# A change to a kernel

A Trainium2 kernel in Tile. Each change is traced through the code before it is run; then its result is given, and at the end why.

## The inputs

The reference program's inputs, by name, type and shape:

~~~text
x: float32 [16, 512, 512]
ctx_768: float32 [16, 120, 384]
g_xattn: float32 [1]
g_ffn: float32 [1]
L0_xattn_Wq: float32 [512, 512]
L0_xattn_bq: float32 [512]
L0_xattn_Wk: float32 [384, 512]
L0_xattn_bk: float32 [512]
L0_xattn_Wv: float32 [384, 512]
L0_xattn_bv: float32 [512]
L0_xattn_Wo: float32 [512, 512]
L0_xattn_bo: float32 [512]
L0_ffn_weight_q: int8 [512, 512]
L0_ffn_weight_scale: float32 [512]
L0_ffn_bias: float32 [512]
~~~

## The kernel

This version passes the check below.

~~~python
from contextlib import ExitStack
import concourse.bass as bass
import concourse.tile as tile
from concourse import mybir, bass_isa
from concourse.masks import make_identity
from concourse._compat import with_exitstack
FP = mybir.dt.float32
HP = mybir.dt.float16
I8 = mybir.dt.int8
I32 = mybir.dt.int32
AF = mybir.ActivationFunctionType
ALU = mybir.AluOpType
AX = mybir.AxisListType
PSUM = bass.MemoryType.PSUM
B, S, D, DC, KV = 16, 512, 512, 384, 120
NS = S // 128
NJ = 4
NG = 4
CQ = D // 128
CK = DC // 128
MAGIC = 12582912.0
PERIOD = 44.0
XBUFS = 5
QSBUFS = 4
XQ_SHARED = False
MSH = 2.0 ** -15
EXPMASK = 0x7F800000
@with_exitstack
def flamingo(ctx, tc, x, y, g_x, g_f, Wq, bq, Wk, bk, Wv, bv, Wo, bo, w8, wsc, fb, out):
    nc = tc.nc
    act, dve, pool, pe, sp = nc.scalar, nc.vector, nc.gpsimd, nc.tensor, nc.sync
    cp = ctx.enter_context(tc.tile_pool(name="const", bufs=1))
    xp = ctx.enter_context(tc.tile_pool(name="xp", bufs=XBUFS))
    fp = ctx.enter_context(tc.tile_pool(name="fp", bufs=2))
    ffp = ctx.enter_context(tc.tile_pool(name="ffp", bufs=4))
    hp = ctx.enter_context(tc.tile_pool(name="hp", bufs=1))
    qsp = ctx.enter_context(tc.tile_pool(name="qsp", bufs=QSBUFS))
    pp = ctx.enter_context(tc.tile_pool(name="pp", bufs=4))
    op = ctx.enter_context(tc.tile_pool(name="op", bufs=4))
    sm = ctx.enter_context(tc.tile_pool(name="sm", bufs=3))
    ps_s = ctx.enter_context(tc.tile_pool(name="ps_s", bufs=1, space=PSUM))
    ps_o = ctx.enter_context(tc.tile_pool(name="ps_o", bufs=1, space=PSUM))
    ps_g = ctx.enter_context(tc.tile_pool(name="ps_g", bufs=4, space=PSUM))
    x_v = x.rearrange("b (p s) d -> b p s d", s=NS)
    o_v = out.rearrange("b (p s) d -> b p s d", s=NS)
    xt = {}
    def load_x(b):
        xt[b] = xp.tile([128, NS, D], FP, tag="x", name=f"x{b}")
        sp.dma_start(out=xt[b], in_=x_v[b])
    load_x(0)
    wf_q = [pp.tile([128, 2, D], FP, tag="P", name=f"wfq{i}") for i in range(2)]
    for i in range(2):
        act.dma_start(out=wf_q[i], in_=Wq[256 * i : 256 * i + 256, :].rearrange("(c p) n -> p c n", p=128))
    bias3 = cp.tile([128, 3, NJ], FP)
    for i, v in enumerate((bq, bk, bv)):
        act.dma_start(out=bias3[:, i, :], in_=v.rearrange("(j p) -> p j", p=128))
    gates = cp.tile([128, 2], FP)
    act.dma_start(out=gates[:, 0:1], in_=g_x.partition_broadcast(128))
    act.dma_start(out=gates[:, 1:2], in_=g_f.partition_broadcast(128))
    tg = cp.tile([128, 2], FP)
    act.activation(tg, gates, AF.Tanh)
    mhalf = cp.tile([128, NS], FP)
    pool.memset(mhalf, -0.5)
    magic = cp.tile([128, 1], FP)
    pool.memset(magic, MAGIC)
    ident = cp.tile([128, 128], HP)
    make_identity(nc, ident)
    sel = cp.tile([KV, NG, 32], FP)
    pool.memset(sel, 0.0)
    for g in range(NG):
        pool.memset(sel[:, g].rearrange("p (a b) -> p a b", b=NG)[:, :, g : g + 1], 1.0)
    ks = [cp.tile([97, NG, NJ, KV], HP, name=f"ks{i}") for i in range(2)]
    kd = cp.tile([128, NJ, NG, KV], HP)
    pool.memset(kd, 0.0)
    yhl = cp.tile([128, 2, DC], HP)
    for i in range(2):
        pool.memset(ks[i][96:97], -(2.0 ** 15))
    pool.memset(yhl, 0.0)
    stat = cp.tile([128, 8], FP)
    sall = cp.tile([128, 8], FP)
    part = cp.tile([128, 8], FP)
    def amax(dst, src, ax):
        dve.tensor_reduce(dst, src, ax, ALU.max, apply_absolute_value=True)
    for i in range(2):
        amax(part[:, i : i + 1], wf_q[i], AX.XY)
    dve.tensor_tensor(stat[:, 0:1], part[:, 0:1], part[:, 1:2], ALU.max)
    amax(stat[:, 1:2], bias3[:, 0, :], AX.X)
    pool.partition_all_reduce(sall[:, 0:2], stat[:, 0:2], 128, bass_isa.ReduceOp.max)
    def pow2(dst, src):
        dve.tensor_scalar(dst, src, 1e-12, None, ALU.max)
        dve.tensor_single_scalar(dst.bitcast(I32), dst.bitcast(I32), EXPMASK, ALU.bitwise_and)
    tq = cp.tile([128, 1], FP)
    dve.scalar_tensor_tensor(tq, sall[:, 1:2], 1.0 / 512, sall[:, 0:1], ALU.mult, ALU.add)
    p_q = cp.tile([128, 1], FP)
    pow2(p_q, tq)
    s_q = cp.tile([128, 1], FP)
    dve.reciprocal(s_q, p_q)
    dve.tensor_scalar(s_q, s_q, 8.0, None, ALU.mult)
    bq4 = cp.tile([128, NJ], FP)
    dve.tensor_scalar(bq4, bias3[:, 0, :], s_q, 4.0, ALU.mult, ALU.mult)
    w_q = cp.tile([128, 2, CQ, D], HP)
    w_k = cp.tile([128, 2, CK, D], HP)
    w_v = cp.tile([128, 2, CK, D], HP)
    w_o = cp.tile([128, 2, CQ, D], HP)
    def split(wt, c0, n, src, s):
        act.activation(wt[:, 0, c0 : c0 + n, :], src, AF.Copy, scale=s)
        dve.scalar_tensor_tensor(
            wt[:, 1, c0 : c0 + n, :], src, s, wt[:, 0, c0 : c0 + n, :], ALU.mult, ALU.subtract
        )
    for i in range(2):
        split(w_q, 2 * i, 2, wf_q[i], s_q)
    y_f = y.rearrange("b k d -> (b k d)").rearrange("(p f) -> p f", p=128)
    NYF = B * KV * DC // 128
    yp = cp.tile([128, 6], FP)
    for i in range(6):
        yt = qsp.tile([128, NYF // 6], FP, tag="qs", name=f"ys{i}")
        sp.dma_start(out=yt, in_=y_f[:, i * (NYF // 6) : (i + 1) * (NYF // 6)])
        amax(yp[:, i : i + 1], yt, AX.X)
    amax(stat[:, 7:8], yp, AX.X)
    def load_k(w, nm):
        ts = [pp.tile([128, 2, D], FP, tag="P", name=f"wf{nm}{i}") for i in range(2)]
        act.dma_start(out=ts[0], in_=w[0:256, :].rearrange("(c p) n -> p c n", p=128))
        act.dma_start(out=ts[1][:, 0:1, :], in_=w[256:384, :].rearrange("(c p) n -> p c n", p=128))
        return ts
    wf_k = load_k(Wk, "k")
    wf_v = load_k(Wv, "v")
    for i, ts in ((2, wf_k), (4, wf_v)):
        amax(part[:, i : i + 1], ts[0], AX.XY)
        amax(part[:, i + 1 : i + 2], ts[1][:, 0, :], AX.X)
        dve.tensor_tensor(stat[:, i : i + 1], part[:, i : i + 1], part[:, i + 1 : i + 2], ALU.max)
    amax(stat[:, 3:4], bias3[:, 1, :], AX.X)
    amax(stat[:, 5:6], bias3[:, 2, :], AX.X)
    wf_o = [hp.tile([128, 2, D], FP, tag=t, name=f"wfo{i}") for i, t in enumerate(("oh", "ol"))]
    for j in range(NJ):
        for i in range(2):
            act.dma_start(
                out=wf_o[i][32 * j : 32 * j + 32],
                in_=Wo[128 * j + 64 * i : 128 * j + 64 * i + 64, :].rearrange("(g d) n -> d g n", d=32),
            )
    for i in range(2):
        amax(part[:, i : i + 1], wf_o[i], AX.XY)
    dve.tensor_tensor(stat[:, 6:7], part[:, 0:1], part[:, 1:2], ALU.max)
    pool.partition_all_reduce(sall[:, 2:8], stat[:, 2:8], 128, bass_isa.ReduceOp.max)
    pv = cp.tile([128, 6], FP)
    dve.tensor_scalar(pv[:, 0:1], sall[:, 2:3], 1e-12, None, ALU.max)
    dve.tensor_scalar(pv[:, 1:2], sall[:, 4:5], 1e-12, None, ALU.max)
    dve.tensor_scalar(pv[:, 2:4], sall[:, 6:8], 1e-12, None, ALU.max)
    ay = cp.tile([128, 1], FP)
    dve.tensor_scalar(ay, sall[:, 7:8], float(DC), None, ALU.mult)
    dve.scalar_tensor_tensor(pv[:, 4:5], sall[:, 2:3], ay, sall[:, 3:4], ALU.mult, ALU.add)
    dve.scalar_tensor_tensor(pv[:, 5:6], sall[:, 4:5], ay, sall[:, 5:6], ALU.mult, ALU.add)
    pow2(pv, pv)
    iv = cp.tile([128, 6], FP)
    dve.reciprocal(iv, pv)
    s8 = cp.tile([128, 4], FP)
    dve.tensor_scalar(s8, iv[:, 0:4], 8.0, None, ALU.mult)
    s_y = s8[:, 3:4]
    py64 = cp.tile([128, 1], FP)
    dve.tensor_scalar(py64, pv[:, 3:4], 1.0 / 64, None, ALU.mult)
    s_k = cp.tile([128, 1], FP)
    dve.tensor_scalar(s_k, iv[:, 4:5], 2.0 ** 9, None, ALU.mult)
    c_k = cp.tile([128, 1], FP)
    dve.scalar_tensor_tensor(c_k, pv[:, 0:1], py64, s_k, ALU.mult, ALU.mult)
    c_v = cp.tile([128, 1], FP)
    dve.tensor_tensor(c_v, pv[:, 1:2], py64, ALU.mult)
    bks = cp.tile([128, NJ], FP)
    dve.tensor_scalar(bks, bias3[:, 1, :], s_k, None, ALU.mult)
    s_o = cp.tile([128, 1], FP)
    dve.tensor_scalar(s_o, iv[:, 5:6], 2.0 ** 13, None, ALU.mult)
    c_o = cp.tile([128, 1], FP)
    dve.scalar_tensor_tensor(c_o, pv[:, 5:6], 2.0 ** -16, pv[:, 2:3], ALU.mult, ALU.mult)
    dve.tensor_tensor(c_o, c_o, tg[:, 0:1], ALU.mult)
    e_s = cp.tile([128, 1], FP)
    dve.scalar_tensor_tensor(e_s, pv[:, 4:5], (32.0 ** -0.5) / (32.0 * 512.0), p_q, ALU.mult, ALU.mult)
    split(w_k, 0, 2, wf_k[0], s8[:, 0:1])
    split(w_k, 2, 1, wf_k[1][:, 0:1, :], s8[:, 0:1])
    split(w_v, 0, 2, wf_v[0], s8[:, 1:2])
    split(w_v, 2, 1, wf_v[1][:, 0:1, :], s8[:, 1:2])
    for i in range(2):
        split(w_o, 2 * i, 2, wf_o[i], s8[:, 2:3])
    bvb = cp.tile([KV, D], FP)
    act.dma_start(out=bvb, in_=bv.partition_broadcast(KV))
    bob = cp.tile([128, D], FP)
    act.dma_start(out=bob, in_=bo.partition_broadcast(128))
    wsg = cp.tile([128, D], FP)
    act.dma_start(out=wsg, in_=wsc.partition_broadcast(128))
    fbb = cp.tile([128, D], FP)
    act.dma_start(out=fbb, in_=fb.partition_broadcast(128))
    dve.tensor_scalar(bob, bob, tg[:, 0:1], None, ALU.mult)
    dve.tensor_scalar(wsg, wsg, tg[:, 1:2], None, ALU.mult)
    dve.tensor_scalar(fbb, fbb, tg[:, 1:2], None, ALU.mult)
    w8t = pp.tile([128, CQ * D // 4], I32, tag="P", name="w8t")
    act.dma_start(out=w8t.rearrange("p (c n) -> p c n", c=CQ), in_=w8.rearrange("(c p) n -> p c n", p=128))
    w8h = pp.tile([128, CQ * D], HP, tag="P", name="w8h")
    pool.tensor_copy(w8h, w8t.bitcast(I8))
    w_f = cp.tile([128, CQ * CQ, 128], HP)
    sp.dma_start_transpose(w_f, w8h)
    w_fv = w_f.rearrange("p (o i) n -> p i o n", i=CQ)
    plan = []
    def at(t, f, *args):
        plan.append((t, len(plan), f, args))
    def rstd_of(mv, tagp):
        ve = sm.tile([128, NS], FP, tag=tagp + "ve", name="ve")
        pool.tensor_scalar(ve, mv[:, :, 1], 1e-5, None, ALU.add)
        r0 = sm.tile([128, NS], FP, tag=tagp + "r0", name="r0")
        pool.tensor_tensor(r0, ve, mhalf, ALU.pow)
        t = sm.tile([128, NS], FP, tag=tagp + "t", name="t")
        pool.tensor_tensor(t, r0, r0, ALU.mult)
        pool.tensor_tensor(t, t, ve, ALU.mult)
        pool.tensor_scalar(t, t, -0.5, 1.5, ALU.mult, ALU.add)
        return r0, t
    xT, V, QS, qhl, OT = {}, {}, {}, {}, {}
    def plan_A(b, T):
        box = {}
        def stats(s):
            if s == 0:
                box["st"] = sm.tile([128, NS, 6], FP, tag="st1", name="st1")
                box["mv"] = sm.tile([128, NS, 2], FP, tag="mv1", name="mv1")
            dve.bn_stats(box["st"][:, s, :], xt[b][:, s, :])
            dve.bn_aggr(box["mv"][:, s, :], box["st"][:, s, :])
        def scal1():
            box["rt"] = rstd_of(box["mv"], "a")
        def scal2():
            box["r4"] = sm.tile([128, NS], FP, tag="r4", name="r4")
            dve.scalar_tensor_tensor(box["r4"], box["rt"][0], 4.0, box["rt"][1], ALU.mult, ALU.mult)
        def norm(s):
            box["xf", s] = ffp.tile([128, D], FP, tag="f", name="xf")
            dve.tensor_scalar(
                box["xf", s], xt[b][:, s, :], box["mv"][:, s, 0:1], box["r4"][:, s : s + 1],
                ALU.subtract, ALU.mult,
            )
        def high(s):
            if s == 0:
                box["xh"] = hp.tile([128, NS, D], HP, tag="xh", name="xh")
            act.activation(box["xh"][:, s, :], box["xf", s], AF.Copy)
        def low(s):
            if s == 0:
                box["xl"] = hp.tile([128, NS, D], HP, tag="xl", name="xl")
            pool.tensor_tensor(box["xl"][:, s, :], box["xf", s], box["xh"][:, s, :], ALU.subtract)
        def addb(s):
            pool.tensor_tensor(xt[b][:, s, :], xt[b][:, s, :], bob, ALU.add)
        def tr(i):
            t = hp.tile([128, NS * CQ, 128], HP, tag=f"xT{i}", name=f"xT{i}")
            sp.dma_start_transpose(t, box[("xh", "xl")[i]].rearrange("p s d -> p (s d)"))
            xT[b, i] = t.rearrange("d (s c) p -> d c s p", c=CQ)
        if b:
            at(T - 66, load_x, b)
        for s in range(NS):
            at(T - 60 + s, stats, s)
        at(T - 55.9, scal1)
        at(T - 54.5, scal2)
        for s in range(NS):
            at(T - 54 + 2.5 * s, norm, s)
            at(T - 53.4 + 2.5 * s, high, s)
            at(T - 52.7 + 2.5 * s, low, s)
            at(T - 22 + 3 * s, addb, s)
        at(T - 44.5, tr, 0)
        at(T - 43.5, tr, 1)
    def plan_K(b, T):
        i = b % 2
        box = {}
        def ld():
            box["y"] = hp.tile([KV, DC], FP, tag="y", name="yt")
            sp.dma_start(out=box["y"], in_=y[b])
        def yhigh():
            act.activation(yhl[0:KV, 0, :], box["y"], AF.Copy, scale=s_y[0:KV])
        def ylow():
            dve.scalar_tensor_tensor(
                yhl[0:KV, 1, :], box["y"], s_y[0:KV], yhl[0:KV, 0, :], ALU.mult, ALU.subtract
            )
        def tr():
            box["yT"] = hp.tile([128, 2, CK, 128], HP, tag="yT", name="yT")
            sp.dma_start_transpose(
                box["yT"].rearrange("d h c p -> d (h c) p"), yhl.rearrange("p h d -> p (h d)")
            )
        def kproj():
            yT = box["yT"]
            pk = ps_g.tile([128, NJ, KV], FP, tag="g", name="pk")
            for j in range(NJ):
                n = 0
                for c in range(CK):
                    for (wi, yi) in ((0, 0), (0, 1), (1, 0)):
                        pe.matmul(
                            pk[:, j, :], w_k[:, wi, c, 128 * j : 128 * j + 128], yT[:, yi, c, 0:KV],
                            start=n == 0, stop=n == 3 * CK - 1,
                        )
                        n += 1
            box["pk"] = pk
        def kfull():
            box["kf"] = hp.tile([128, NJ, KV], FP, tag="kf", name="kf")
            dve.scalar_tensor_tensor(
                box["kf"], box["pk"], c_k, bks.unsqueeze(2).to_broadcast([128, NJ, KV]),
                ALU.mult, ALU.add,
            )
        def khigh():
            box["kh"] = hp.tile([128, NJ, KV], HP, tag="kh", name="kh")
            act.activation(box["kh"], box["kf"], AF.Copy)
        def klow():
            box["kl"] = hp.tile([128, NJ, KV], HP, tag="kl", name="kl")
            pool.tensor_tensor(box["kl"], box["kf"], box["kh"], ALU.subtract)
        def dkd(g):
            r = slice(32 * g, 32 * g + 32)
            sp.dma_start(out=kd[r, :, g, :], in_=box["kh"][r])
        def dks(g):
            r = slice(32 * g, 32 * g + 32)
            sp.dma_start(out=ks[i][0:32, g], in_=box["kh"][r])
            sp.dma_start(out=ks[i][32:64, g], in_=box["kh"][r])
            sp.dma_start(out=ks[i][64:96, g], in_=box["kl"][r])
        def vproj():
            yT = box["yT"]
            box["pv"] = pvv = ps_g.tile([KV, D], FP, tag="g", name="pvv")
            n = 0
            for c in range(CK):
                for (yi, wi) in ((0, 0), (0, 1), (1, 0)):
                    pe.matmul(
                        pvv, yT[:, yi, c, 0:KV], w_v[:, wi, c, :], start=n == 0, stop=n == 3 * CK - 1
                    )
                    n += 1
        def vfull():
            V[b] = fp.tile([KV, D], FP, tag="V", name="V")
            dve.scalar_tensor_tensor(V[b], box["pv"], c_v[0:KV], bvb, ALU.mult, ALU.add)
        at(T - 72, ld)
        at(T - 58, yhigh)
        at(T - 57, ylow)
        at(T - 56, tr)
        at(T - 52, kproj)
        at(T - 49.8, kfull)
        at(T - 49, khigh)
        at(T - 48.4, klow)
        for g in range(NG):
            at(T - 48.3 + 0.7 * g, dkd, g)
            at(T - 42 + 2 * g, dks, g)
        at(T - 14, vproj)
        at(T - 11.5, vfull)
    def plan_Q(b, T):
        box = {}
        def proj(j):
            box["p", j] = pq = ps_g.tile([128, S], FP, tag="g", name="pq")
            n = 0
            for c in range(CQ):
                for (wi, xi) in ((0, 0), (0, 1), (1, 0)):
                    pe.matmul(
                        pq.rearrange("p (s t) -> p s t", t=128),
                        w_q[:, wi, c, 128 * j : 128 * j + 128], xT[b, xi][:, c],
                        start=n == 0, stop=n == 3 * CQ - 1,
                    )
                    n += 1
        def high(j):
            if j == 0:
                qhl[b] = fp.tile([128, NJ, S], HP, tag="qh", name="qh")
            act.activation(qhl[b][:, j, :], box["p", j], AF.Identity, bias=bq4[:, j : j + 1])
        def low(j):
            if j == 0:
                box["ql"] = hp.tile([128, NJ, S], HP, tag="xl", name="ql")
            dve.scalar_tensor_tensor(
                box["ql"][:, j, :], box["p", j], bq4[:, j : j + 1], qhl[b][:, j, :],
                ALU.add, ALU.subtract,
            )
        def stack(g):
            t = qsp.tile([97, NJ, S], HP, tag="qs", name=f"qs{b}_{g}")
            QS[b, g] = t
            r = slice(32 * g, 32 * g + 32)
            sp.dma_start(out=t[0:32], in_=qhl[b][r])
            sp.dma_start(out=t[32:64], in_=box["ql"][r])
            sp.dma_start(out=t[64:96], in_=qhl[b][r])
        def mx(j, s):
            box["m", j, s] = pm = ps_g.tile([128, NG, KV], FP, tag="g", name="pm")
            pe.matmul(pm, qhl[b][:, j, 128 * s : 128 * s + 128], kd[:, j], start=True, stop=True)
        def red(j, s):
            if j == 0 and s == 0:
                box["M"] = sm.tile([128, NS, NG, NJ], FP, tag="M", name="M")
            dve.tensor_reduce(box["M"][:, s, :, j], box["m", j, s], AX.X, ALU.max)
        def mh():
            box["Mh"] = sm.tile([128, NS, NG * NJ], HP, tag="Mh", name="Mh")
            dve.tensor_scalar(box["Mh"], box["M"].rearrange("p s g j -> p s (g j)"), MSH, None, ALU.mult)
        def mt():
            box["pmt"] = pmt = ps_g.tile([16, S], FP, tag="g", name="pmt")
            for s in range(NS):
                pe.matmul(pmt[:, 128 * s : 128 * s + 128], box["Mh"][:, s, :], ident, start=True, stop=True)
        def me():
            box["mT"] = hp.tile([16, S], HP, tag="mT", name="mT")
            act.activation(box["mT"], box["pmt"], AF.Copy)
        def row(g):
            sp.dma_start(out=QS[b, g][96:97], in_=box["mT"][4 * g : 4 * g + 4, :])
        for j in range(NJ):
            t = T - 40 + 6.5 * j
            at(t, proj, j)
            at(t + 2.8, high, j)
            at(t + 3.5, low, j)
            for s in range(NS):
                at(t + 4 + 1.4 * s, mx, j, s)
                at(t + 4.4 + 1.4 * s, red, j, s)
        for g in range(NG):
            at(T - 16.3 + 2 * g, stack, g)
            at(T - 8.3 + 0.7 * g, row, g)
        at(T - 11.4, mh)
        at(T - 11.0, mt)
        at(T - 10.5, me)
    def plan_D(b, T):
        i = b % 2
        box = {}
        P = {}
        def sc(g, h):
            box["s", g, h] = pss = ps_s.tile([KV, 2, S], FP, tag="s", name="pss")
            for k in range(2):
                j = 2 * h + k
                pe.matmul(pss[:, k, :], ks[i][:, g, j, :], QS[b, g][:, j, :], start=True, stop=True)
        def ex(g, h):
            P[g, h] = pp.tile([KV, 2, S], FP, tag="P", name="P")
            act.activation(P[g, h], box["s", g, h], AF.Exp, scale=e_s[0:KV])
        def av(g):
            if g == 0:
                box["den"] = ps_o.tile([128, S], FP, tag="den", name="den")
            box["o"] = po = ps_o.tile([128, S], FP, tag="o", name="po")
            for j in range(NJ):
                r = slice(32 * j, 32 * j + 32)
                pe.matmul(po[r], V[b][:, 128 * j + 32 * g : 128 * j + 32 * g + 32],
                          P[g, j // 2][:, j % 2, :], start=True, stop=True, tile_position=(0, 32 * j))
            for j in range(NJ):
                r = slice(32 * j, 32 * j + 32)
                pe.matmul(box["den"][r], sel[:, g, :], P[g, j // 2][:, j % 2, :],
                          start=g == 0, stop=g == NG - 1, tile_position=(0, 32 * j))
        def ev(g):
            box["u", g] = op.tile([128, S], FP, tag="ou", name="ou")
            act.activation(box["u", g], box["o"], AF.Copy, scale=s_o)
        def rec():
            box["rc"] = hp.tile([128, S], FP, tag="rc", name="rc")
            dve.reciprocal(box["rc"], box["den"])
        def shuf(g):
            box["R", g] = ffp.tile([128, D], FP, tag="f", name="R")
            dve.stream_shuffle(box["R", g], box["rc"], [g] * 32)
        def mul(g):
            pool.tensor_tensor(box["u", g], box["u", g], box["R", g], ALU.mult)
        def high(g):
            if g == 0:
                OT[b, 0] = hp.tile([128, NG, S], HP, tag="oh", name="oh")
            act.activation(OT[b, 0][:, g, :], box["u", g], AF.Copy)
        def low(g):
            if g == 0:
                OT[b, 1] = hp.tile([128, NG, S], HP, tag="ol", name="ol")
            pool.tensor_tensor(OT[b, 1][:, g, :], box["u", g], OT[b, 0][:, g, :], ALU.subtract)
        for g in range(NG):
            for h in range(2):
                t = T + 5.5 * (2 * g + h)
                at(t, sc, g, h)
                at(t + 0.6, ex, g, h)
            at(T + 5.5 * (2 * g + 1) + 2.6, av, g)
            at(T + 5.5 * (2 * g + 1) + 4.7, ev, g)
            at(T + 46.8 + 2.0 * g, shuf, g)
            at(T + 47.5 + 2.5 * g, mul, g)
            at(T + 48.9 + 2.5 * g, high, g)
            at(T + 50.1 + 2.5 * g, low, g)
        at(T + 43.3, rec)
    def plan_W(b, T):
        box = {}
        def wo(s):
            box["w", s] = pw = ps_g.tile([128, D], FP, tag="g", name="pw")
            n = 0
            for g in range(NG):
                for (oi, wi) in ((0, 0), (0, 1), (1, 0)):
                    pe.matmul(pw, OT[b, oi][:, g, 128 * s : 128 * s + 128], w_o[:, wi, g, :],
                              start=n == 0, stop=n == 3 * NG - 1)
                    n += 1
        def res(s):
            x1 = xt[b][:, s, :]
            dve.scalar_tensor_tensor(x1, box["w", s], c_o, x1, ALU.mult, ALU.add)
            if s == 0:
                for k, n in (("st", 6), ("mv", 2)):
                    box[k] = sm.tile([128, NS, n], FP, tag=k + "2", name=k)
                for k in ("am", "nm"):
                    box[k] = sm.tile([128, NS], FP, tag=k, name=k)
            dve.bn_stats(box["st"][:, s, :], x1)
            dve.bn_aggr(box["mv"][:, s, :], box["st"][:, s, :])
        def neg(s):
            pool.tensor_scalar(box["nm"][:, s : s + 1], box["mv"][:, s, 0:1], -1.0, None, ALU.mult)
        def cen(s):
            if s == 0:
                box["xc"] = hp.tile([128, NS, D], FP, tag="xc", name="xc")
            act.activation(box["xc"][:, s, :], xt[b][:, s, :], AF.Identity, bias=box["nm"][:, s : s + 1])
        def mxa(s):
            amax(box["am"][:, s : s + 1], box["xc"][:, s, :], AX.X)
        def addb(s):
            pool.tensor_tensor(xt[b][:, s, :], xt[b][:, s, :], fbb, ALU.add)
        def scal1():
            r0, t = rstd_of(box["mv"], "w")
            box["r"] = sm.tile([128, NS], FP, tag="r2", name="r2")
            pool.tensor_tensor(box["r"], r0, t, ALU.mult)
        def scal2():
            a = sm.tile([128, NS], FP, tag="a2", name="a2")
            dve.tensor_tensor(a, box["am"], box["r"], ALU.mult)
            dve.tensor_scalar(a, a, 1e-6, None, ALU.max)
            box["xs"] = sm.tile([128, NS], FP, tag="xs", name="xs")
            pool.tensor_scalar(box["xs"], a, 1.0 / 127.0, None, ALU.mult)
            ra = sm.tile([128, NS], FP, tag="ra", name="ra")
            dve.reciprocal(ra, a)
            box["qs"] = sm.tile([128, NS], FP, tag="qsc", name="qsc")
            dve.scalar_tensor_tensor(box["qs"], ra, 127.0, box["r"], ALU.mult, ALU.mult)
        def quant(s):
            xc = box["xc"]
            act.activation(xc[:, s, :], xc[:, s, :], AF.Identity, bias=magic, scale=box["qs"][:, s : s + 1])
        def integ(s):
            if s == 0:
                box["q"] = hp.tile([128, NS, D], HP, tag="xT0" if XQ_SHARED else "xq", name="xq")
            dve.tensor_scalar(box["q"][:, s, :], box["xc"][:, s, :], MAGIC, None, ALU.subtract)
        def tr():
            box["T"] = hp.tile([128, NS * CQ, 128], HP, tag="xqT", name="xqT")
            sp.dma_start_transpose(box["T"], box["q"].rearrange("p s d -> p (s d)"))
        def ffn(s):
            box["f", s] = pf = ps_g.tile([128, D], FP, tag="g", name="pf")
            for c in range(CQ):
                pe.matmul(pf.rearrange("p (o n) -> p o n", n=128), box["T"][:, s * CQ + c, :],
                          w_fv[:, c], start=c == 0, stop=c == CQ - 1)
        def deq(s):
            box["t", s] = ffp.tile([128, D], FP, tag="f", name="t")
            dve.scalar_tensor_tensor(
                box["t", s], box["f", s], box["xs"][:, s : s + 1], wsg, ALU.mult, ALU.mult
            )
        def fin(s):
            pool.tensor_tensor(xt[b][:, s, :], xt[b][:, s, :], box["t", s], ALU.add)
        def store():
            sp.dma_start(out=o_v[b], in_=xt[b])
        for s in range(NS):
            t = T + 60 + 6.2 * s
            at(t, wo, s)
            at(t + 2.7, res, s)
            at(t + 4.1, neg, s)
            at(t + 4.3, cen, s)
            at(t + 5.0, mxa, s)
            at(T + 87 + 1.3 * s, addb, s)
            at(T + 86.7 + 0.9 * s, quant, s)
            at(T + 87.5 + 0.9 * s, integ, s)
            at(T + 95.5 + 4 * s, ffn, s)
            at(T + 96.6 + 4 * s, deq, s)
            at(T + 97.4 + 4 * s, fin, s)
        at(T + 83.2, scal1)
        at(T + 85.8, scal2)
        at(T + 91, tr)
        at(T + 111, store)
    for b in range(B):
        for p in (plan_A, plan_K, plan_Q, plan_D, plan_W):
            p(b, PERIOD * b)
    for _, _, f, args in sorted(plan, key=lambda p: p[:2]):
        f(*args)
_INS = [
    "x", "ctx_768", "g_xattn", "g_ffn", "L0_xattn_Wq", "L0_xattn_bq", "L0_xattn_Wk", "L0_xattn_bk",
    "L0_xattn_Wv", "L0_xattn_bv", "L0_xattn_Wo", "L0_xattn_bo", "L0_ffn_weight_q",
    "L0_ffn_weight_scale", "L0_ffn_bias",
]
def build(nc, args):
    with tile.TileContext(nc) as tc, tc.manual_schedule():
        flamingo(tc, *args)
def kernel(**inputs):
    import numpy as _np
    import concourse.bacc as _bacc
    from concourse.bass_utils import run_bass_kernel_spmd as _run
    nc = _bacc.Bacc("TRN2", target_bir_lowering=False, num_devices=1)
    arrays, args = {}, []
    for name in _INS:
        a = _np.ascontiguousarray(inputs[name])
        if a.dtype.itemsize == 1:
            a = a.view(_np.int32)
        arrays[f"in_{name}_dram"] = a
        args.append(
            nc.dram_tensor(f"in_{name}_dram", a.shape, mybir.dt.from_np(a.dtype), kind="ExternalInput").ap()
        )
    args.append(nc.dram_tensor("out_0_dram", (B, S, D), FP, kind="ExternalOutput").ap())
    build(nc, args)
    r = _run(nc, [arrays], core_ids=[0])
    return r.results[0]["out_0_dram"]
~~~

## The check

Each version is built for the chip and then run in the instruction-level simulator with its race detector on. The run must end, and the outputs must be finite and agree with the reference within bounds. A version can fail by a data race, a semaphore race, a deadlock, NaN or inf, wrong values, a read of memory that it has not written, or a refusal by the build. The simulator fills memory that was never written with NaN and refuses most reads of bytes that still belong to an earlier tile. Tile gives a tile its slot at its first write; tiles of one tag take their slots in the order in which the code first writes them, while other ready work may be reordered; a deadlock over slots is found when the kernel is built.

## Change 1, to the kernel above

~~~diff
--- before.py
+++ after.py
@@ -20,7 +20,8 @@
 CK = DC // 128
 MAGIC = 12582912.0
 PERIOD = 44.0
-XBUFS = 5
+PBUFS = 5
+XBUFS = 4
 QSBUFS = 4
 XQ_SHARED = False
 MSH = 2.0 ** -15
@@ -35,7 +36,7 @@
     ffp = ctx.enter_context(tc.tile_pool(name="ffp", bufs=4))
     hp = ctx.enter_context(tc.tile_pool(name="hp", bufs=1))
     qsp = ctx.enter_context(tc.tile_pool(name="qsp", bufs=QSBUFS))
-    pp = ctx.enter_context(tc.tile_pool(name="pp", bufs=4))
+    pp = ctx.enter_context(tc.tile_pool(name="pp", bufs=PBUFS))
     op = ctx.enter_context(tc.tile_pool(name="op", bufs=4))
     sm = ctx.enter_context(tc.tile_pool(name="sm", bufs=3))
     ps_s = ctx.enter_context(tc.tile_pool(name="ps_s", bufs=1, space=PSUM))
@@ -244,18 +245,18 @@
             sp.dma_start_transpose(t, box[("xh", "xl")[i]].rearrange("p s d -> p (s d)"))
             xT[b, i] = t.rearrange("d (s c) p -> d c s p", c=CQ)
         if b:
-            at(T - 66, load_x, b)
+            at(T - 54, load_x, b)
         for s in range(NS):
-            at(T - 60 + s, stats, s)
-        at(T - 55.9, scal1)
-        at(T - 54.5, scal2)
+            at(T - 47 + s, stats, s)
+        at(T - 42.9, scal1)
+        at(T - 41.5, scal2)
         for s in range(NS):
-            at(T - 54 + 2.5 * s, norm, s)
-            at(T - 53.4 + 2.5 * s, high, s)
-            at(T - 52.7 + 2.5 * s, low, s)
-            at(T - 22 + 3 * s, addb, s)
-        at(T - 44.5, tr, 0)
-        at(T - 43.5, tr, 1)
+            at(T - 41.4 + 2 * s, norm, s)
+            at(T - 40.9 + 2 * s, high, s)
+            at(T - 40.3 + 2 * s, low, s)
+            at(T - 12 + 3 * s, addb, s)
+        at(T - 33, tr, 0)
+        at(T - 32, tr, 1)
     def plan_K(b, T):
         i = b % 2
         box = {}
@@ -319,19 +320,19 @@
         def vfull():
             V[b] = fp.tile([KV, D], FP, tag="V", name="V")
             dve.scalar_tensor_tensor(V[b], box["pv"], c_v[0:KV], bvb, ALU.mult, ALU.add)
-        at(T - 72, ld)
-        at(T - 58, yhigh)
-        at(T - 57, ylow)
-        at(T - 56, tr)
-        at(T - 52, kproj)
-        at(T - 49.8, kfull)
-        at(T - 49, khigh)
-        at(T - 48.4, klow)
+        at(T - 60, ld)
+        at(T - 52, yhigh)
+        at(T - 51, ylow)
+        at(T - 50, tr)
+        at(T - 43.9, kproj)
+        at(T - 41.8, kfull)
+        at(T - 41, khigh)
+        at(T - 40.4, klow)
         for g in range(NG):
-            at(T - 48.3 + 0.7 * g, dkd, g)
-            at(T - 42 + 2 * g, dks, g)
-        at(T - 14, vproj)
-        at(T - 11.5, vfull)
+            at(T - 40 + 0.7 * g, dkd, g)
+            at(T - 30 + 2 * g, dks, g)
+        at(T + 0.1, vproj)
+        at(T + 2.2, vfull)
     def plan_Q(b, T):
         box = {}
         def proj(j):
@@ -383,19 +384,20 @@
         def row(g):
             sp.dma_start(out=QS[b, g][96:97], in_=box["mT"][4 * g : 4 * g + 4, :])
         for j in range(NJ):
-            t = T - 40 + 6.5 * j
+            t = T - 27 + 2.7 * j
             at(t, proj, j)
-            at(t + 2.8, high, j)
-            at(t + 3.5, low, j)
+            at(t + 2.7, high, j)
+            at(t + 3.4, low, j)
             for s in range(NS):
-                at(t + 4 + 1.4 * s, mx, j, s)
-                at(t + 4.4 + 1.4 * s, red, j, s)
+                n = NS * j + s
+                at(T - 23 + 1.1 * n, mx, j, s)
+                at(T - 22.6 + 1.1 * n, red, j, s)
         for g in range(NG):
-            at(T - 16.3 + 2 * g, stack, g)
-            at(T - 8.3 + 0.7 * g, row, g)
-        at(T - 11.4, mh)
-        at(T - 11.0, mt)
-        at(T - 10.5, me)
+            at(T - 14.5 + 2 * g, stack, g)
+            at(T - 4.2 + 0.7 * g, row, g)
+        at(T - 5.6, mh)
+        at(T - 5.4, mt)
+        at(T - 4.9, me)
     def plan_D(b, T):
         i = b % 2
         box = {}
@@ -441,16 +443,16 @@
             pool.tensor_tensor(OT[b, 1][:, g, :], box["u", g], OT[b, 0][:, g, :], ALU.subtract)
         for g in range(NG):
             for h in range(2):
-                t = T + 5.5 * (2 * g + h)
+                t = T + 3 + 1.8 * (2 * g + h)
                 at(t, sc, g, h)
                 at(t + 0.6, ex, g, h)
-            at(T + 5.5 * (2 * g + 1) + 2.6, av, g)
-            at(T + 5.5 * (2 * g + 1) + 4.7, ev, g)
-            at(T + 46.8 + 2.0 * g, shuf, g)
-            at(T + 47.5 + 2.5 * g, mul, g)
-            at(T + 48.9 + 2.5 * g, high, g)
-            at(T + 50.1 + 2.5 * g, low, g)
-        at(T + 43.3, rec)
+            at(t + 1.6, av, g)
+            at(t + 3.6, ev, g)
+            at(T + 22.5 + 0.7 * g, shuf, g)
+            at(T + 23.2 + 2.4 * g, mul, g)
+            at(T + 24.4 + 2.4 * g, high, g)
+            at(T + 25.7 + 2.4 * g, low, g)
+        at(T + 19, rec)
     def plan_W(b, T):
         box = {}
         def wo(s):
@@ -520,22 +522,22 @@
         def store():
             sp.dma_start(out=o_v[b], in_=xt[b])
         for s in range(NS):
-            t = T + 60 + 6.2 * s
+            t = T + 33.6 + 2.65 * s
             at(t, wo, s)
             at(t + 2.7, res, s)
             at(t + 4.1, neg, s)
             at(t + 4.3, cen, s)
             at(t + 5.0, mxa, s)
-            at(T + 87 + 1.3 * s, addb, s)
-            at(T + 86.7 + 0.9 * s, quant, s)
-            at(T + 87.5 + 0.9 * s, integ, s)
-            at(T + 95.5 + 4 * s, ffn, s)
-            at(T + 96.6 + 4 * s, deq, s)
-            at(T + 97.4 + 4 * s, fin, s)
-        at(T + 83.2, scal1)
-        at(T + 85.8, scal2)
-        at(T + 91, tr)
-        at(T + 111, store)
+            at(T + 51.5 + 1.3 * s, addb, s)
+            at(T + 49.5 + 0.8 * s, quant, s)
+            at(T + 50.3 + 0.8 * s, integ, s)
+            at(T + 71 + 1 * s, ffn, s)
+            at(T + 72 + 1 * s, deq, s)
+            at(T + 72.8 + 1.3 * s, fin, s)
+        at(T + 46.8, scal1)
+        at(T + 48.3, scal2)
+        at(T + 53.5, tr)
+        at(T + 80, store)
     for b in range(B):
         for p in (plan_A, plan_K, plan_Q, plan_D, plan_W):
             p(b, PERIOD * b)
~~~

### Trace

1. The hunks, in order.
   - Constants: new `PBUFS = 5`; `XBUFS` goes 5 to 4.
   - `pp` takes `bufs=PBUFS` (tag "P").
   - plan_A: times of `load_x`, `stats`, `scal1`, `scal2`, `norm`, `high`, `low`, `addb`, `tr` (tags x, f, xh, xl, xT0, xT1, sm tags).
   - plan_K: times of all steps (tags y, yT, kf, kh, kl, V, g; tiles `yhl`, `kd`, `ks`).
   - plan_Q: `proj` every 2.7, `mx`/`red` numbered by `n = NS * j + s` (tags g, qh, xl, qs, M, Mh, mT).
   - plan_D: score pairs every 1.8 from T+3 (tags s, den, o, P, ou, rc, f, oh, ol).
   - plan_W: times (tags g, xc, xq, xqT, f, sm tags; tile x).
   No operand, shape or engine changes, so operand legality is untouched.

2. Space. Tag x loses one slot of 4*512*4 = 8192 bytes per partition. Tag P gains one of 2*512*4 = 4096. The total falls by 4 KiB, and PSUM stays at 2+2+4 = 8 banks. Closed.

3. Are four x slots enough? `load_x` is at T-54 and `store` at T+80. The load of b+3 is at T+78, so four tiles live together. The load of b+4 is at T+122, after T+80. For b=0 the store is at 80 and x4 loads at 122. Closed by `at(T + 80, store)`.

4. Tag P. Setup order is wfq0, wfq1, wfk0, wfk1, wfv0, then wfv1, which needs a freed slot; `split(w_q, ...)` has been emitted by then. w8t and w8h reuse slots whose splits are also emitted earlier. In plan_D, P(g,0) is first written at T+3.6+3.6g and P(g,1) at T+5.4+3.6g; `av(g)` is at T+6.4+3.6g. The next pair starts at T+7.2+3.6g, so at most two live. Closed.

5. plan_A order. Stats end at -44, `scal1` -42.9, `scal2` -41.5, `norm(0)` -41.4, `high(0)` -40.9, `low(0)` -40.3, `low(3)` -34.3, `tr` -33 and -32. The first `proj` is at -27 and the last at -18.9; the next xT write is at T+11. `addb` runs from -12 to -3, after `norm(3)` at -35.4 and before `res` at T+36.3. Closed.

6. Tag xl is shared by `xl` and `ql`. xl is last read at -32. ql is written from -23.6 to -15.5 and last read by `stack(3)` at -8.5; the next xl is at T+3.7. Closed.

7. plan_Q order. `high(j)` is at -24.3+2.7j, and the first `mx` of j at -23+4.4j, always later. The last `red` is at -6.1, `mh` -5.6, `mt` -5.4, `me` -4.9, rows -4.2 to -2.1. `stack(g)` ends at -8.5, so each qs tile exists before its row 96. `sc` ends at T+15.6; the next `stack` is at T+29.5. Closed, with four qs slots.

8. Persistent tiles. `kd` is written from -40 to -37.9, read until -6.5, rewritten from T+4. `ks[i]` is written from -30 to -24, read from T+3 to T+15.6, rewritten for b+2 from T+58. `yhl` is written at -52 and -51, read at -50, rewritten at T-8. Their values stay per batch.

9. Tag g, four slots, times taken modulo 44 (tile: first write to last read).
   - w3 41.55 to 0.25, pk 0.1 to 2.2, pvv 0.1 to 2.2: three live.
   - q0 17 to 20.4, q1 19.7 to 23.1, q2 22.4 to 25.8, q3 25.1 to 28.5; pm(n) 21+1.1n for 0.4. At 25.4: q2, q3, pm4, three live.
   - pf at 27, 28, 29, 30, each for 1.0. At 28: q3, pf0, pm6, pf1, at most four, even if ties fall badly.
   - w0 33.6 to 36.3, w1 36.25 to 38.95, pmt 38.6 to 39.1, w2 38.9 to 41.6: at most three.
   Slots come from a free pool, so a count of four suffices. Closed.

10. Tag f, four slots. xf lives 2.6 to 9.7. R: shuffles 22.5 to 24.6, `mul` at 23.2, 25.6, 28, 30.4. t: 28 to 31, `fin` at 28.8, 30.1, 31.4, 32.7. The peak is three. Closed.

11. plan_D. `ev(g)` is at T+8.4+3.6g, before `av(g+1)` at T+10+3.6g. den is complete at T+17.2 and `rec` is at T+19; shuffles start at T+22.5. ou is last read at T+32.9 and next written at T+52.4. oh/ol are read by `wo` until T+41.55 and rewritten at T+68.4. V is written at T+2.2, before `av(0)` at T+6.4. Closed.

12. plan_W. `low(3)` at T+32.9 precedes `wo(0)` at T+33.6. The last `res` is at T+44.25, last `mxa` T+46.55, `scal1` T+46.8, `scal2` T+48.3, `quant` from T+49.5, last `integ` T+52.7, `tr` T+53.5, `ffn` from T+71. fbb's `addb` starts at T+51.5, after `cen(3)` at T+45.85. xqT is last read at T+74 and rewritten at T+97.5. The last `fin` is at T+76.7, before the store. xs lives under one period and `sm` has three slots. Closed.

13. Tag yT, one slot in `hp`. `at(T - 50, tr)` writes it; `at(T - 43.9, kproj)` and `at(T + 0.1, vproj)` read it. The span is 50.1, longer than 44. `tr` of b+1 comes at T-6, while `vproj` of b is still to come at T+0.1. The old pair was -56 and -14, a span of 42. Does this overlap close a cycle?

14. The new transpose must wait for vproj(b), so no bytes are overwritten early. A cycle needs vproj(b) to depend on that transpose. kproj(b+1) does, at (T+44)-43.9. For b=0 the keys are 0.1 and 44-43.9, about 0.1000000000000014. For later b the exact difference keeps that sign, and rounding can only make the keys equal; then the index `len(plan)` puts vproj(b) first. So TensorE has vproj(b) ahead of kproj(b+1).

15. What else stands before vproj(b) on TensorE after T-6? `mt` at -5.4 and `wo(2)`, `wo(3)` of b-1 at -5.1 and -2.45. They need Mh, OT and free g slots, released by `red` and `res` (VectorE) and `me` (ScalarE). None needs a sync-queue DMA issued after the transpose: the rows at -4.2 feed only `sc` at T+3. If the sync queue stalls, vproj(b) still runs, frees the slot, and transpose, rows and kproj(b+1) follow. The overlap costs time. The remaining risk is a builder that insists on every release preceding the write in code order; the printed lines do not show `tc.manual_schedule()` doing so.

16. Weighing. All tags but yT free their slots in plan order; no read precedes its write; persistent tiles keep their batch. The riskiest access is the yT write of b+1 before vproj(b), closed by the sort on `p[:2]`, which keeps vproj(b) before kproj(b+1). A pass is forecast; a build deadlock on yT is the one alternative.

Verdict before the run: it passes the check (chance of passing: 60 in 100).

### Result

The version passed the check.

## Why change 1 passed

A near version read memory that it had not written, or went out of bounds:

~~~text
RuntimeError: Attempt to read data for sbuf tensor oh_790 (id: 131) accessed memory that's potentially conflicting with
  - wfo0_193 (line 134, id: 42)
~~~

From that version to this one:

~~~diff
--- before.py
+++ after.py
@@ -523,5 +523,5 @@
             sp.dma_start(out=o_v[b], in_=xt[b])
         for s in range(NS):
-            t = T + 31 + 2.8 * s
+            t = T + 33.6 + 2.65 * s
             at(t, wo, s)
             at(t + 2.7, res, s)
@@ -529,13 +529,13 @@
             at(t + 4.3, cen, s)
             at(t + 5.0, mxa, s)
-            at(T + 49 + 1.3 * s, addb, s)
-            at(T + 47 + 0.8 * s, quant, s)
-            at(T + 47.8 + 0.8 * s, integ, s)
+            at(T + 51.5 + 1.3 * s, addb, s)
+            at(T + 49.5 + 0.8 * s, quant, s)
+            at(T + 50.3 + 0.8 * s, integ, s)
             at(T + 71 + 1 * s, ffn, s)
             at(T + 72 + 1 * s, deq, s)
             at(T + 72.8 + 1.3 * s, fin, s)
-        at(T + 44.3, scal1)
-        at(T + 45.8, scal2)
-        at(T + 51, tr)
+        at(T + 46.8, scal1)
+        at(T + 48.3, scal2)
+        at(T + 53.5, tr)
         at(T + 80, store)
     for b in range(B):
~~~

The deciding place is the gap between writing `OT` and its first use by TensorE. Each `wo(s)` loops over all `NG` groups, so even `wo(0)` reads `OT[b, 0][:, 3, ...]` and `OT[b, 1][:, 3, ...]`. Those are written last, by `high(3)` at T+24.4+7.2 = T+31.6 and `low(3)` at T+25.7+7.2 = T+32.9.

The plan list is sorted by time and emitted in that order. The code order therefore decides which write a read sees. The passing version has `t = T + 33.6 + 2.65 * s`, so `wo(0)` follows `low(3)` by 0.7.

The near version has `t = T + 31 + 2.8 * s`, which emits `wo(0)` at T+31, before either write. Group 3 of `oh` then still holds bytes of the setup tile `wfo0`, which takes the same tag through `enumerate(("oh", "ol"))` in a one-slot pool. The message names exactly that pair, `oh_790` and `wfo0_193`. The deciding rule, that a read must come after its write in emission order, comes from the code plus the message.

`yT` outlives one period (T-50 to T+0.1), yet its release `vproj(b)` precedes `kproj(b+1)` on TensorE, so no cycle forms.

On a chip. No chip run of this version is shown, and a pass in the simulator leaves that open.

The trace in hindsight. The forecast was right. Step 12 decided it: "`low(3)` at T+32.9 precedes `wo(0)` at T+33.6" is the very order the near version breaks. Steps 13 to 15 decided the other risk, `yT`, by the TensorE order of `vproj(b)` before `kproj(b+1)`. Step 15 left one guess open, a builder that "insists on every release preceding the write in code order"; the pass settles that this build does not refuse it. Its "The overlap costs time" is not run. Step 16 ranked `yT` as riskiest and not `oh`, though step 12 had closed `oh`.

To carry over. When a hand-timed plan is compressed, compute the time of the last slice written to a tile (here `low(3)`) and compare it with the first consumer that reads all slices (here `wo(0)`). Where a tile outlives its period in a one-slot tag, check also that its last reader comes first on its engine.
